# A change to a kernel

A Trainium2 kernel in Tile. Each change is traced through the code before it is run; then its result is given, and at the end why.

## The inputs

From the reference program:

~~~python
kernel_name = 'mk_macaron_d1_jaxref_r4_1d248c'
_drawn_inputs = setup_inputs
def setup_inputs(seed: int=0):
    np.random.seed(seed)
    _w = jnp.asarray
    def _L0_attn_setup():
        import jax, jax.numpy as jnp
        import numpy as np
        import math
        B, S, D = (4, 512, 256)
        H = 16
        HD = D // H
        DL = 64
        LAMBDA_DECAY = 0.01
        key = jax.random.key(seed)
        ks = jax.random.split(key, 8)
        sc = lambda fan_in: 1.0 / math.sqrt(fan_in)
        return {'x': jax.random.normal(ks[0], (B, S, D), dtype=jnp.float32), 'W_q': jax.random.normal(ks[1], (D, D), dtype=jnp.float32) * sc(D), 'W_k': jax.random.normal(ks[2], (D, D), dtype=jnp.float32) * sc(D), 'W_v': jax.random.normal(ks[3], (D, D), dtype=jnp.float32) * sc(D), 'W_o': jax.random.normal(ks[4], (D, D), dtype=jnp.float32) * sc(D), 'W_down_kv': jax.random.normal(ks[5], (D, DL), dtype=jnp.float32) * sc(D), 'W_up_k': jax.random.normal(ks[6], (DL, D), dtype=jnp.float32) * sc(DL), 'W_up_v': jax.random.normal(ks[7], (DL, D), dtype=jnp.float32) * sc(DL)}
    _L0_attn_in = _L0_attn_setup()
    def _L0_ffn_setup():
        import jax, jax.numpy as jnp
        import numpy as np
        EMBED = 256
        NUM_EXPERTS = 8
        TOP_K = 2
        key = jax.random.key(seed)
        ks = jax.random.split(key, 6)
        scale = EMBED ** (-0.5)
        return {'x': jax.random.normal(ks[0], (4, 1024, EMBED), jnp.float32), 'router_w': jax.random.normal(ks[1], (EMBED, NUM_EXPERTS), jnp.float32) * scale, 'router_b': jnp.zeros((NUM_EXPERTS,), jnp.float32), 'we_gate': jax.random.normal(ks[2], (NUM_EXPERTS, EMBED, EMBED), jnp.float32) * scale, 'we_up': jax.random.normal(ks[3], (NUM_EXPERTS, EMBED, EMBED), jnp.float32) * scale, 'we_down': jax.random.normal(ks[4], (NUM_EXPERTS, EMBED, EMBED), jnp.float32) * scale}
    _L0_ffn_in = _L0_ffn_setup()
    _d = {'L0_attn_x': _L0_attn_in['x'], 'L0_attn_W_q': _L0_attn_in['W_q'], 'L0_attn_W_k': _L0_attn_in['W_k'], 'L0_attn_W_v': _L0_attn_in['W_v'], 'L0_attn_W_o': _L0_attn_in['W_o'], 'L0_attn_W_down_kv': _L0_attn_in['W_down_kv'], 'L0_attn_W_up_k': _L0_attn_in['W_up_k'], 'L0_attn_W_up_v': _L0_attn_in['W_up_v'], 'L0_ffn_router_w': _L0_ffn_in['router_w'], 'L0_ffn_router_b': _L0_ffn_in['router_b'], 'L0_ffn_we_gate': _L0_ffn_in['we_gate'], 'L0_ffn_we_up': _L0_ffn_in['we_up'], 'L0_ffn_we_down': _L0_ffn_in['we_down']}
    _x0 = _d['L0_attn_x']
    _d['L0_attn_x'] = jax.random.normal(jax.random.fold_in(jax.random.key(seed), 1), (16, 1024, 256), dtype=_x0.dtype)
    del _x0
    return _d
def setup_inputs(seed=0):
    import zlib
    import numpy as np
    out = dict(_drawn_inputs(seed))
    spreads = {'L0_ffn_router_b': (0.0, 0.1)}
    factors = {}
    for name, (base, spread) in spreads.items():
        noise = np.random.default_rng([zlib.crc32(name.encode()), seed]).standard_normal(out[name].shape)
        drawn = base * np.exp(spread * noise) if base else spread * noise
        out[name] = jnp.asarray(drawn.astype(out[name].dtype))
    for name, factor in factors.items():
        out[name] = (out[name] * factor).astype(out[name].dtype)
    return out
~~~

## The kernel

This version passes the check below. Parts that the changes do not touch are left out, as marked.

~~~python
from collections import deque
from contextlib import ExitStack
import numpy as np
import concourse.bass as bass
import concourse.tile as tile
from concourse import mybir
from concourse.bass import IndirectOffsetOnAxis, ds
F32 = mybir.dt.float32
F32R = mybir.dt.float32r
I32 = mybir.dt.int32
AF = mybir.ActivationFunctionType
ALU = mybir.AluOpType
AX = mybir.AxisListType
PSUM = bass.MemoryType.PSUM
DRAM = bass.MemoryType.DRAM
PE = mybir.EngineType.PE
P = 128
D = 256
E = 8
S = 1024
H = 16
HD = 16
LAM = 0.01
EPS = 1e-5
VW = HD + 1
def constants():
    k = np.arange(P)
    nt = ntiles(max(CHUNKS))
    ti = np.broadcast_to(np.arange(nt, dtype=np.float32)[None, :, None], (1, nt, E)).reshape(1, nt * E)
    i = np.arange(S, dtype=np.float64) - S // 2
    tab = np.stack([np.exp(LAM * i), np.exp(-LAM * i)])
    dd = np.exp(-2 * LAM * np.maximum(k[:, None] - k[None, :], 0))
    c = np.arange(2 * S - P)
    return {
        "c_ident": np.eye(P, dtype=np.float32),
        "c_tri": (k[:, None] < k[None, :]).astype(np.float32),
        "c_ti": np.ascontiguousarray(ti),
        "c_decay": tab.astype(np.float32),
        "c_diag": dd.astype(np.float32),
        "c_toep": (np.exp(-LAM * np.abs(k[:, None] - (c[None, :] - (S - P)))) / 16).astype(np.float32),
        "c_blk": (k[:, None] // HD == k[None, :] // HD).astype(np.float32),
    }
class InOrder:
    def __init__(self, tc, eng):
        self.tc, self.eng = tc, eng
    def __getattr__(self, nm):
        f = getattr(self.eng, nm)
        def g(*a, **k):
            r = f(*a, **k)
            self.tc.keep_in_program_order(r)
            return r
        return g
def ntiles(ct):
    return (2 * ct) // P + E - 1
class Moe:
    def __init__(self, tc, ctx, ins, chunks, tag, xs, ys):
        self.tc, self.nc, self.ins, self.chunks, self.tag = tc, tc.nc, ins, chunks, tag
        self.xs, self.ys = xs, ys
        self.info = {}
        nc = tc.nc
        self.pe, self.ve, self.ac, self.gp = (InOrder(tc, e) for e in (nc.tensor, nc.vector, nc.scalar, nc.gpsimd))
        mk = lambda n, b, **k: ctx.enter_context(tc.tile_pool(name=n + tag, bufs=b, **k))
        self.cp = mk("cp", 1)
        self.px = mk("px", 5)
        self.pn = mk("pn", 9)
        self.pr = mk("pr", 2)
        self.p3 = mk("p3", 3)
        self.p4 = mk("p4", 4)
        self.pc = mk("pc", 2)
        self.ps_t = mk("ps_t", 3, space=PSUM)
        self.ps_g = mk("ps_g", 2, space=PSUM)
        self.ps_y = mk("ps_y", 1, space=PSUM)
        self.ps_r = mk("ps_r", 2, space=PSUM)
        cp = self.cp
        t = tag
        self.ident = cp.tile([P, P], F32, name="ident" + t)
        nc.sync.dma_start(self.ident, ins["c_ident"])
        self.tri = cp.tile([P, P], F32, name="tri" + t)
        nc.sync.dma_start(self.tri, ins["c_tri"])
        self.ones = cp.tile([P, P], F32, name="ones" + t)
        nc.vector.memset(self.ones, 1.0)
        self.rw = cp.tile([P, 2, E], F32, name="rw" + t)
        nc.sync.dma_start(self.rw, ins["L0_ffn_router_w"].rearrange("(k p) e -> p k e", p=P))
        self.rb = cp.tile([P, E], F32, name="rb" + t)
        nc.sync.dma_start(self.rb, ins["L0_ffn_router_b"].unsqueeze(0).to_broadcast([P, E]))
        nt = ins["c_ti"].shape[1] // E
        self.ti = cp.tile([1, nt, E], F32, name="ti" + t)
        nc.sync.dma_start(self.ti.rearrange("p n e -> p (n e)"), ins["c_ti"])
        self.desc = cp.tile([P, E], F32, name="desc" + t)
        for e in range(E):
            nc.vector.memset(self.desc[:, e : e + 1], float(E - e))
        self.mhalf = cp.tile([P, 4], F32, name="mhalf" + t)
        nc.vector.memset(self.mhalf, -0.5)
        self.W1 = cp.tile([P, E, 2, 2, 512], F32R, name="W1" + t)
        self.W2 = cp.tile([P, E, 2, 2, D], F32R, name="W2" + t)
    def load_weights(self):
        nc = self.nc
        ins = self.ins
        W1f = self.W1.rearrange("p e h k n -> p (e h k n)")
        W2f = self.W2.rearrange("p e h k n -> p (e h k n)")
        self.W1f, self.W2f = W1f, W2f
        for e in range(E):
            wa = self.pn.tile([P, 4, D], F32, name="xn" + self.tag)
            for j, nm in enumerate(("L0_ffn_we_gate", "L0_ffn_we_up")):
                nc.scalar.dma_start(
                    wa.rearrange("p (k j) n -> p k j n", j=2)[:, :, j, :], ins[nm][e].rearrange("(k p) n -> p k n", p=P)
                )
            wb = self.pn.tile([P, 4, D], F32, name="xn" + self.tag)
            nc.scalar.dma_start(wb[:, 0:2], ins["L0_ffn_we_down"][e].rearrange("(k p) n -> p k n", p=P))
            for src, dst in (
                (wa.rearrange("p (k j) n -> p k (j n)", j=2), self.W1[:, e]),
                (wb[:, 0:2], self.W2[:, e]),
            ):
                self.ac.activation(dst[:, 0], src, AF.Copy)
                self.ve.tensor_tensor(dst[:, 1], src, dst[:, 0].bitcast(F32), ALU.subtract)
            yield
    def n_route(self, c):
        return self.chunks[c][1] // 256 + 8
    def routed(self, c, xin):
        yield from self.route(c, xin)
        yield from self.slots(c)
    def n_routed(self, c):
        return self.n_route(c) + 14
    def n_scatter(self, c):
        return self.chunks[c][1] // 128
    def n_combine(self, c):
        return self.chunks[c][1] // 128 + 5
    def route(self, c, xin):
        nc = self.nc
        c0, ct = self.chunks[c]
        G = ct // P
        t = self.tag
        MG = max(n for _, n in self.chunks) // P
        lg = self.pr.tile([P, MG, E], F32, name="lg" + t)[:, :G]
        xts, xns, mvs, rss, xTs = {}, [], {}, {}, {}
        def load(u):
            r0 = c0 + (u // 2) * 512
            xts[u] = self.px.tile([P, 2, D], F32, name="xt" + t)
            nc.sync.dma_start(xts[u], xin[r0 : r0 + 512, :].rearrange("(p a) d -> p a d", a=4)[:, (u % 2) * 2 : (u % 2) * 2 + 2])
        def stats(u):
            st = self.p3.tile([P, 2, 6], F32, name="st" + t)
            mv = self.p4.tile([P, 2, 2], F32, name="mv" + t)
            for a in range(2):
                self.ve.bn_stats(st[:, a], xts[u][:, a])
                self.ve.bn_aggr(mv[:, a], st[:, a])
            ve = self.p4.tile([P, 2], F32, name="ve" + t)
            self.ve.tensor_scalar(ve, mv[:, :, 1], EPS, None, ALU.add)
            rs = self.p4.tile([P, 2], F32, name="rs" + t)
            self.gp.tensor_tensor(rs, ve, self.mhalf[:, :2], ALU.pow)
            mvs[u], rss[u] = mv, rs
        def norm(u):
            if u % 2 == 0:
                xns.append(self.pn.tile([P, 4, D], F32, name="xn" + t))
            mv, rs = mvs.pop(u), rss.pop(u)
            for a in range(2):
                self.ve.tensor_scalar(
                    xns[-1][:, (u % 2) * 2 + a], xts[u][:, a], mv[:, a, 0:1], rs[:, a : a + 1], ALU.subtract, ALU.mult
                )
        def trans(u):
            tp = self.ps_t.tile([P, 4, P], F32, name="tp" + t)
            for a in range(2):
                for k in range(2):
                    self.pe.transpose(tp[:, a * 2 + k], xns[u // 2][:, (u % 2) * 2 + a, k * P : k * P + P], self.ident)
            xTs[u] = self.p3.tile([P, 4, P], F32, name="xT" + t, bufs=3)
            self.ac.activation(xTs[u], tp, AF.Copy)
        def logits(u):
            xT = xTs.pop(u)
            lp = self.ps_r.tile([P, 2, E], F32, name="lp" + t, tag="rr" + t)
            for a in range(2):
                for k in range(2):
                    self.pe.matmul(lp[:, a], xT[:, a * 2 + k], self.rw[:, k], start=(k == 0), stop=(k == 1), skip_group_check=True)
            self.ve.tensor_tensor(lg[:, u * 2 : u * 2 + 2], lp, self.rb.unsqueeze(1).to_broadcast([P, 2, E]), ALU.add)
        self.info[c] = (lg, xns)
        yield from pipe(ct // 256, [(load, 0), (stats, 2), (norm, 4), (trans, 5), (logits, 7)])
    def slots(self, c):
        nc, tc = self.nc, self.tc
        ct = self.chunks[c][1]
        G = ct // P
        NT = ntiles(ct)
        t = self.tag
        pr = self.pr
        MG = max(n for _, n in self.chunks) // P
        MNT = ntiles(max(n for _, n in self.chunks))
        lg, xns = self.info[c]
        V = self.ve
        f3 = lambda nm, tag=None: pr.tile([P, MG, E], F32, name=nm + t, tag=(tag or nm) + t, bufs=1)[:, :G]
        f2 = lambda nm, dt=F32, b=1: pr.tile([P, MG], dt, name=nm + t, bufs=b)[:, :G]
        f1 = lambda nm, dt=F32: pr.tile([P, E], dt, name=nm + t, bufs=1)
# ... lines 189 to 193 left out
        for j in range(2):
# ... lines 195 to 202 left out
            V.tensor_tensor(o, eq, bc(fm), ALU.is_equal)
            oh.append(o)
            ms.append(m)
            if j == 0:
                l2 = f3("l2")
                V.scalar_tensor_tensor(l2, o, -3.0e38, lg, ALU.mult, ALU.add)
                src = l2
            yield
        dm = f2("dm")
        V.tensor_tensor(dm, ms[1], ms[0], ALU.subtract)
        ex = f2("ex")
        self.ac.activation(ex, dm, AF.Exp)
        den = f2("den")
        V.tensor_scalar(den, ex, 1.0, 2.0, ALU.add, ALU.mult)
        w1 = f2("w1", F32, 4)
        w2 = f2("w2", F32, 4)
        V.reciprocal(w1, den)
        V.tensor_tensor(w2, w1, ex, ALU.mult)
        ohs = f3("ohs")
        V.tensor_tensor(ohs, oh[0], oh[1], ALU.add)
        yield
        pre = self.ps_r.tile([P, MG, E], F32, name="pre" + t, tag="rr" + t)[:, :G]
        self.pe.matmul(pre, self.tri, ohs, start=True, stop=True)
        cnt = self.ps_r.tile([P, MG, E], F32, name="cnt" + t, tag="rr" + t)[:, :G]
# ... lines 227 to 233 left out
        while s < G:
            a, b = sc[cur], sc[1 - cur]
            V.tensor_copy(b[:, :s], a[:, :s])
            V.tensor_tensor(b[:, s:], a[:, s:], a[:, : G - s], ALU.add)
            cur = 1 - cur
            s *= 2
            yield
        inc = sc[cur]
        pos = f3("pos")
        V.tensor_tensor(pos, inc, cs, ALU.subtract)
        V.tensor_tensor(pos, pos, pre, ALU.add)
        ni = f1("ni", I32)
        V.tensor_scalar(ni, inc[:, G - 1], float(P - 1), None, ALU.add)
        ni2 = f1("ni2", I32)
        V.tensor_single_scalar(ni2, ni, 7, ALU.arith_shift_right)
# ... lines 249 to 251 left out
        for j, s in enumerate((1, 2, 4)):
            a, b = ca[j], ca[j + 1]
            V.tensor_copy(b[:, :s], a[:, :s])
            V.tensor_tensor(b[:, s:], a[:, s:], a[:, : E - s], ALU.add)
        end = ca[3]
        base = f1("base")
        V.tensor_tensor(base, end, tl, ALU.subtract)
        V.tensor_scalar(base, base, float(P), None, ALU.mult)
        V.tensor_tensor(pos, pos, bg(base), ALU.add)
        yield
        sl = []
        for j in range(2):
            pj = f3("pj", "eq")
            V.tensor_tensor(pj, oh[j], pos, ALU.mult)
            sf = f2("sf")
            V.tensor_reduce(sf, pj, AX.X, ALU.add)
            si = f2(f"slot{j}", I32, 4)
            V.tensor_copy(si, sf)
            sl.append(si)
            yield
        cmp = pr.tile([1, MNT, E], F32, name="cmp" + t, bufs=1)[:, :NT]
        V.tensor_tensor(cmp, self.ti[:, :NT], end[0:1].unsqueeze(1).to_broadcast([1, NT, E]), ALU.is_ge)
        ef = pr.tile([1, MNT], F32, name="ef" + t, bufs=1)[:, :NT]
        V.tensor_reduce(ef, cmp, AX.X, ALU.add)
        ei = pr.tile([1, MNT, 2], I32, name="ei" + t, bufs=3)[:, :NT]
        V.tensor_scalar(ei[:, :, 0], ef, float(E - 1), 2048.0, ALU.min, ALU.mult)
        V.tensor_scalar(ei[:, :, 1], ef, float(E - 1), 1024.0, ALU.min, ALU.mult)
        yield
        self.info[c] = (sl, w1, w2, ei, xns)
    def scatter(self, c):
        nc, tc = self.nc, self.tc
        ct = self.chunks[c][1]
        sl, xns = self.info[c][0], self.info[c][4]
        xs = self.xs[c % 2]
        grp = f"sc{self.tag}{c}"
        first = True
        for g in range(ct // 512):
            for a in range(4):
                for j in range(2):
                    col = g * 4 + a
                    r = nc.gpsimd.indirect_dma_start(
                        out=xs[0 : ntiles(ct) * P, :],
                        out_offset=IndirectOffsetOnAxis(ap=sl[j][:, col : col + 1], axis=0),
                        in_=xns[g][:, a, :],
                        in_offset=None,
                    )
                    if not first:
                        tc.declare_no_dep(r.ins, group=grp, reason="slots are distinct")
                    tc.add_to_no_dep_group(grp, r.ins)
                    first = False
                yield
    def experts(self, c):
        nc = self.nc
        t = self.tag
        _, ct = self.chunks[c]
        NT = ntiles(ct)
        ei = self.info[c][3]
# ... lines 309 to 311 left out
        def load(i):
            n = min(2, NT - i)
            x = self.p3.tile([P, 2, D], F32, name="xe" + t, bufs=2)
            nc.sync.dma_start(x[:, :n], xs[i * P : (i + n) * P, :].rearrange("(a p) d -> p a d", p=P))
            for j in range(n):
                xl[i + j] = x[:, j]
        def split(src, nm):
            hi = self.p3.tile([P, 2, P], F32R, name=nm + "h" + t, bufs=2)
            lo = self.p3.tile([P, 2, P], F32R, name=nm + "l" + t, bufs=2)
            self.ac.activation(hi, src, AF.Copy)
            self.ve.tensor_tensor(lo, src, hi.bitcast(F32), ALU.subtract)
            return hi, lo
        def tpx(i):
            tp = self.ps_t.tile([P, 4, P], F32, name="tp" + t)[:, :2]
            x = xl.pop(i)
            for k in range(2):
                self.pe.transpose(tp[:, k], x[:, k * P : k * P + P], self.ident)
            st[i] = [split(tp, "x")]
        def mm(ps, hl, wf, off, n):
            hi, lo = hl
            seq = [(hi, 0, 0), (hi, 0, 1), (hi, 1, 0), (hi, 1, 1), (lo, 0, 0), (lo, 0, 1)]
            for q, (s, w, k) in enumerate(seq):
                self.pe.matmul(
                    ps, s[:, k], wf[:, ds(off + (w * 2 + k) * n, n)], start=(q == 0), stop=(q == 5)
                )
        def gu(i):
            o1 = regs[i, 0]
            ps = self.ps_g.tile([P, 512], F32, name="gu" + t)
            mm(ps, st[i][0], self.W1f, o1, 512)
            sg = self.p3.tile([P, D], F32, name="sg" + t)
            self.ac.activation(sg, ps[:, :D], AF.Silu)
            self.ve.tensor_tensor(sg, ps[:, D:], sg, ALU.mult)
            st[i].append(sg)
        def tph(i):
            tp = self.ps_t.tile([P, 4, P], F32, name="tp" + t)[:, :2]
            for k in range(2):
                self.pe.transpose(tp[:, k], st[i][1][:, k * P : k * P + P], self.ident)
            st[i].append(split(tp, "h"))
        def dn(i):
            o2 = regs[i, 1]
            ps = self.ps_y.tile([P, D], F32, name="yp" + t)
            mm(ps, st[i][2], self.W2f, o2, D)
            y = self.p3.tile([P, D], F32, name="y" + t)
            self.ac.activation(y, ps, AF.Copy)
            nc.sync.dma_start(ys[i * P : (i + 1) * P, :], y)
            del st[i]
# ... lines 358 to 360 left out
        def rl(i):
            for j in range(2):
                regs[i, j] = nc.values_load(
                    ei[0:1, i, j : j + 1], engines=[PE], min_val=0, max_val=7 * (2048, 1024)[j],
                    skip_runtime_bounds_check_because="the expert number is clamped on chip")
        for i in range(-1, NT + 2):
            if i % 2 == 1 and i + 3 < NT:
# ... lines 368 to 375 left out
            if 0 <= i - 2 < NT:
                dn(i - 2)
            yield
    def combine(self, c, xin, xout):
        nc = self.nc
        t = self.tag
        c0, ct = self.chunks[c]
        sl, w1, w2 = self.info[c][:3]
        ys = self.ys[c % 2]
        xts, yts = {}, {}
        def gather(n):
            if n % 2 == 0:
                r0 = c0 + (n // 4) * 512
                xts[n // 2] = self.pc.tile([P, 2, D], F32, name="xc" + t, bufs=4)
                nc.sync.dma_start(xts[n // 2], xin[r0 : r0 + 512, :].rearrange("(p a) d -> p a d", a=4)[:, n % 4 : n % 4 + 2])
            for j in range(2):
                yts[n, j] = self.pc.tile([P, D], F32, name=f"yt{j}" + t, bufs=6)
                self.gp.indirect_dma_start(
                    out=yts[n, j][:, :], out_offset=None, in_=ys[0 : ntiles(ct) * P, :],
                    in_offset=IndirectOffsetOnAxis(ap=sl[j][:, n : n + 1], axis=0),
                )
        def add(n):
            xt = xts[n // 2]
            for j, w in enumerate((w1, w2)):
                self.ve.scalar_tensor_tensor(xt[:, n % 2], yts.pop((n, j)), w[:, n : n + 1], xt[:, n % 2], ALU.mult, ALU.add)
            if n % 2 == 1:
                r0 = c0 + (n // 4) * 512
                o = xout[r0 : r0 + 512, :].rearrange("(p a) d -> p a d", a=4)
                nc.sync.dma_start(o[:, n % 4 - 1 : n % 4 + 1], xt)
        yield from pipe(ct // P, [(gather, 0), (add, 5)])
def pipe(n, stages):
    for i in range(n + stages[-1][1]):
        for f, lag in reversed(stages):
            if 0 <= i - lag < n:
                f(i - lag)
        yield
def drain(gen):
    for _ in gen:
        pass
def weave(main, n, others):
    done = [0] * len(others)
    for i, _ in enumerate(main):
        f = (i + 1) / n
        for k, (g, m, a, b) in enumerate(others):
            while done[k] < m * min(1.0, (f - a) / (b - a)):
                done[k] += 1
                next(g, None)
    for g, *_ in others:
        drain(g)
def chain(*gens):
    for g in gens:
        yield from g
def moe(tc, ins, xin, xout, chunks, tag, xs, ys, fresh):
    nc = tc.nc
    with ExitStack() as ctx:
        m = Moe(tc, ctx, ins, chunks, tag, xs, ys)
        n = len(chunks)
        def prefill(k, r0, r1):
            for r in range(r0, r1, 512):
                e = min(512, r1 - r) // P
                nc.sync.dma_start(xs[k][r : r + e * P, :].rearrange("(a p) d -> p a d", p=P), z[:, :e])
        rows = [ntiles(x) * P for _, x in chunks]
        r0 = m.route(0, xin)
        next(r0)
        if fresh:
            z = m.pn.tile([P, 4, D], F32, name="xn" + tag)
            nc.vector.memset(z, 0.0)
            prefill(0, 0, rows[0])
        weave(r0, m.n_route(0), [(m.load_weights(), 8, 0.0, 1.0)])
        drain(m.slots(0))
        weave(m.scatter(0), m.n_scatter(0), [(m.routed(1, xin), m.n_routed(1), 0.0, 1.0)])
        if fresh:
            prefill(1, 0, max(rows[1::2]))
            prefill(0, rows[0], max(rows[0::2]))
        for c in range(n):
            others = []
            if c + 1 < n:
                others.append((m.scatter(c + 1), m.n_scatter(c + 1), 0.0, 0.93))
            if c > 0:
                others.append((m.combine(c - 1, xin, xout), m.n_combine(c - 1), 0.0, 0.93))
            if c + 2 < n:
                others.append((m.routed(c + 2, xin), m.n_routed(c + 2), 0.05, 0.95))
            weave(m.experts(c), ntiles(chunks[c][1]) + 3, others)
        drain(m.combine(n - 1, xin, xout))
class Attn:
    def __init__(self, tc, ctx, ins, nb, xin, xout, tag="B"):
        self.tc, self.nc, self.ins, self.nb, self.xin, self.xout = tc, tc.nc, ins, nb, xin, xout
        nc = tc.nc
        self.pe = InOrder(tc, nc.tensor)
        mk = lambda n, b, **k: ctx.enter_context(tc.tile_pool(name=n + tag, bufs=b, **k))
        self.cp = cp = mk("cp", 1)
        self.t1 = mk("t1", 1)
        self.t2 = mk("t2", 2)
        self.pp = mk("pp", 6)
        self.dp = mk("dp", 2, space=DRAM)
        self.ps_s = mk("ps_s", 3, space=PSUM)
        self.ps_o = mk("ps_o", 1, space=PSUM)
        self.ps_m = mk("ps_m", 1, space=PSUM)
        L = lambda n: ins["L0_attn_" + n]
        self.ident = cp.tile([P, P], F32, name="identB")
        nc.sync.dma_start(self.ident, ins["c_ident"])
        self.diag = cp.tile([P, P], F32, name="diagB")
        nc.sync.dma_start(self.diag, ins["c_diag"])
        self.mhalf = cp.tile([P, 2], F32, name="mhalfB")
        nc.vector.memset(self.mhalf, -0.5)
        self.tab = cp.tile([P, 2, S], F32, name="tabB")
        for v in range(2):
            nc.sync.dma_start(self.tab[:, v], ins["c_decay"][1 - v : 2 - v, :].to_broadcast([P, S]))
        def split(dst_h, dst_l, src):
            nc.scalar.activation(dst_h, src, AF.Copy)
            nc.vector.tensor_tensor(dst_l, src, dst_h.bitcast(F32), ALU.subtract)
        def wload(nm, src_ap, shape, scale=None):
            st = self.t1.tile(shape, F32, name="wst", tag="ah")
            nc.sync.dma_start(st, src_ap)
            if scale is not None:
                nc.scalar.mul(st, st, scale)
            hi = cp.tile(shape, F32R, name=nm + "h")
            lo = cp.tile(shape, F32R, name=nm + "l")
            split(hi, lo, st)
            return hi, lo
        r = lambda ap: ap.rearrange("(k p) n -> p k n", p=P)
        self.wq = wload("wq", r(L("W_q")), [P, 2, D], 1.0 / 16)
        self.wo = wload("wo", r(L("W_o")), [P, 2, D])
        self.up = []
        for nm in ("W_up_k", "W_up_v"):
            st = self.t1.tile([P, 2, D], F32, name="wst", tag="ah")[:, 0]
            nc.sync.dma_start(st[0:64], L(nm))
            nc.sync.dma_start(st[64:128], L(nm))
            hi = cp.tile([P, D], F32R, name=nm + "h")
            lo = cp.tile([P, D], F32R, name=nm + "l")
            split(hi, lo, st)
            self.up.append((hi, lo))
        wk = self.t1.tile([P, 2, D], F32, name="wst", tag="ah")
        wv = self.t1.tile([P, 2, D], F32, name="wst2", tag="al")
        nc.sync.dma_start(wk, r(L("W_k")))
        nc.sync.dma_start(wv, r(L("W_v")))
        nc.vector.tensor_tensor(wk, wk, wv, ALU.add)
        wkT = self.t1.tile([P, 2, D], F32, name="wst2", tag="al")
        for m in range(2):
            tp = self.ps_m.tile([P, 512], F32, name="m")
# ... lines 516 to 518 left out
        wd = self.t1.tile([P, 2, 2, 64], F32, name="wd", tag="ah")
        for j in range(2):
            nc.sync.dma_start(wd[:, :, j, :], r(L("W_down_kv")))
        hi = cp.tile([P, 2, P], F32R, name="wlh")
        lo = cp.tile([P, 2, P], F32R, name="wll")
        self.wl = (hi, lo)
        for d in range(2):
            tp = self.ps_m.tile([P, 512], F32, name="m")
# ... lines 527 to 529 left out
        self.V = [cp.tile([P, 8, H, VW], F32, name=f"V{i}") for i in range(2)]
        for v in self.V:
            nc.gpsimd.memset(v[:, :, :, HD : HD + 1], 1.0)
        self.Q = [[cp.tile([P, 2, S], F32R, name=f"Q{i}{a}") for a in range(2)] for i in range(2)]
        self.K = [[cp.tile([P, 2, S], F32R, name=f"K{i}{a}") for a in range(4)] for i in range(2)]
# ... lines 535 to 537 left out
        self.O = self.ps_o.tile([P, 512], F32, name="O")
# ... lines 539 to 541 left out
    def prep(self, b):
        nc, ins = self.nc, self.ins
        dq = self.dp.tile([2, H, HD, 2, S], F32, name="dq")
        dk = self.dp.tile([H, 2, HD, 2, S], F32, name="dk")
        self.st[b] = (dq, dk)
        V = self.V[b % 2]
        mm = self.pe.matmul
        for hf in range(2):
            xT = {}
            xh = self.t1.tile([P, 2, 512], F32R, name="xTh")
            xl = self.t1.tile([P, 2, 512], F32R, name="xTl")
            xs = []
            for t2 in range(2):
                T = hf * 4 + t2 * 2
                x = self.t2.tile([P, 2, D], F32, name="xb")
                r0 = b * S + T * P
                nc.sync.dma_start(x, self.xin[r0 : r0 + 256, :].rearrange("(a p) d -> p a d", p=P))
                stt = self.t2.tile([P, 2, 6], F32, name="stt")
                mv = self.t2.tile([P, 2, 2], F32, name="mv")
# ... lines 561 to 563 left out
                rs = self.t2.tile([P, 2], F32, name="rs")
                nc.vector.tensor_scalar(rs, mv[:, :, 1], EPS, None, ALU.add)
                rs2 = self.t2.tile([P, 2], F32, name="rs2")
                nc.gpsimd.tensor_tensor(rs2, rs, self.mhalf, ALU.pow)
                xs.append((x, mv, rs2))
                yield
            for t2 in range(2):
                x, mv, rs2 = xs[t2]
                for a in range(2):
                    nc.vector.tensor_scalar(x[:, a], x[:, a], mv[:, a, 0:1], rs2[:, a : a + 1], ALU.subtract, ALU.mult)
                tp = self.ps_m.tile([P, 512], F32, name="m").rearrange("p (k a c) -> p k a c", k=2, a=2)
# ... lines 575 to 580 left out
                nc.vector.tensor_tensor(xl[:, :, c], tv, xh[:, :, c].bitcast(F32), ALU.subtract)
                yield
            cols = slice(hf * 512, hf * 512 + 512)
            def rows(ps, dst, m):
                ys = []
                for v in range(2):
                    y = self.t2.tile([P, 512], F32, name="yq")
                    nc.vector.tensor_tensor(y, ps, self.tab[:, v if dst is dq else 1 - v, cols], ALU.mult)
                    ys.append(y)
                for v in range(2):
                    z = self.t2.tile([P, 2, 512], F32R, name="yz")
                    nc.vector.tensor_copy(z[:, 0], ys[v])
                    (nc.gpsimd if v else nc.vector).tensor_tensor(z[:, 1], ys[v], z[:, 0].bitcast(F32), ALU.subtract)
                    if dst is dq:
                        nc.sync.dma_start(
                            dq[:, m * 8 : m * 8 + 8, :, v, cols].rearrange("l h c s -> (h c) l s"), z.bitcast(F32)
# ... lines 597 to 600 left out
            for m in range(2):
                ps = self.ps_m.tile([P, 512], F32, name="m")
# ... lines 603 to 607 left out
                rows(ps, dq, m)
                yield
                yield
            ps = self.ps_m.tile([P, 512], F32, name="m")
            wh, wl = self.wl
# ... lines 613 to 615 left out
            lat = self.t1.tile([P, 512], F32R, name="lat")
            nc.vector.tensor_copy(lat, ps)
            nc.vector.tensor_tensor(lat[64:128], ps[64:128], lat[64:128].bitcast(F32), ALU.subtract)
            yield
            for m in range(2):
                ps = self.ps_m.tile([P, 512], F32, name="m")
                for i in range(2):
                    mm(ps, self.up[0][i][:, m * P : m * P + P], lat, start=(i == 0), stop=(i == 1))
                rows(ps, dk, m)
                yield
                yield
            for t2 in range(2):
                ps = self.ps_m.tile([P, 512], F32, name="m")
# ... lines 629 to 632 left out
                T = hf * 4 + t2 * 2
                nc.vector.tensor_copy(V[:, T : T + 2, :, 0:HD], ps.rearrange("p (a h c) -> p a h c", a=2, h=H))
                yield
    def load(self, b, g):
        nc = self.nc
# ... lines 638 to 650 left out
    def s_unit(self, b, g, hf, T):
# ... lines 652 to 656 left out
        for a in range(2):
            sp = self.ps_s.tile([P, 2, 512], F32, name="s")
# ... lines 659 to 667 left out
            pt = self.pp.tile([P, 2, 512], F32, name="p")
# ... lines 669 to 671 left out
    def av_unit(self, b, g, hf, T, pts):
        nc = self.nc
        V = self.V[b % 2]
        for j in range(4):
            self.pe.matmul(
                self.O[32 * j : 32 * j + VW, :], V[:, T, g * 4 + j, :], pts[j // 2][:, j % 2, :],
                start=(T == 0), stop=(T == 7), skip_group_check=True, tile_position=(0, 32 * j),
            )
    def norm(self, b, g, hf):
        nc = self.nc
        osb = self.t2.tile([P, 512], F32, name="osb")
        nc.vector.tensor_copy(osb, self.O)
        if b not in self.att:
            self.att[b] = self.t1.tile([P, 8, D], F32, name="att")
        att = self.att[b]
        def piece():
            tp = self.ps_m.tile([P, 512], F32, name="m")
            for q in range(4):
                self.pe.transpose(tp[:, q * P : q * P + P], osb[:, q * P : q * P + P], self.ident)
            tv = tp.rearrange("p (q h c) -> p q h c", q=4, h=4)
            rc = self.t2.tile([P, 4, 4], F32, name="rc")
            nc.vector.reciprocal(rc, tv[:, :, :, HD])
            nc.vector.tensor_tensor(
                att[:, hf * 4 : hf * 4 + 4, g * 64 : g * 64 + 64].rearrange("p q (h c) -> p q h c", h=4),
                tv[:, :, :, 0:HD], rc.unsqueeze(3).to_broadcast([P, 4, 4, HD]), ALU.mult,
            )
        return piece
    def finish(self, b):
# ... lines 700 to 702 left out
        for t2 in range(4):
            T = t2 * 2
            tp = self.ps_m.tile([P, 512], F32, name="m")
# ... lines 706 to 708 left out
            ah = self.t1.tile([P, 512], F32R, name="ah", tag="ah")
            al = self.t1.tile([P, 512], F32R, name="al", tag="al")
            nc.vector.tensor_copy(ah, tp)
            nc.vector.tensor_tensor(al, tp, ah.bitcast(F32), ALU.subtract)
            xr = self.t2.tile([P, 2, D], F32, name="xr")
# ... lines 714 to 716 left out
            ps = self.ps_m.tile([P, 512], F32, name="m")
# ... lines 718 to 725 left out
    LAG = 2
    def run(self):
# ... lines 728 to 747 left out
        def av(now):
            b, g, hf, T, pts = pend.popleft()
            self.av_unit(b, g, hf, T, pts)
            if T == 7:
                jobs.append((now + 2, self.norm(b, g, hf)))
                if g == 3 and hf == 1:
                    jobs.append((now + 2, self.finish(b)))
# ... lines 755 to 772 left out
        while step(n + 10):
            pass
def attention(tc, ins, xin, xout, nb):
    with ExitStack() as ctx:
        Attn(tc, ctx, ins, nb, xin, xout).run()
def score_guard(tc, ins, pool):
    nc = tc.nc
    with ExitStack() as c:
        sp = c.enter_context(tc.tile_pool(name="gs", bufs=1))
        pp = c.enter_context(tc.tile_pool(name="gps", bufs=2, space=PSUM))
        L = lambda n: ins["L0_attn_" + n]
        r = lambda ap: ap.rearrange("(k p) n -> p k n", p=P)
        ident = sp.tile([P, P], F32, name="g_id")
        blk = sp.tile([P, P], F32, name="g_blk")
        ones = sp.tile([P, P], F32, name="g_ones")
# ... lines 788 to 791 left out
        for n in ("W_q", "W_k", "W_v"):
            w[n] = sp.tile([P, 2, D], F32, name="g_" + n)
            nc.sync.dma_start(w[n], r(L(n)))
        wd = sp.tile([P, 2, 64], F32, name="g_wd")
        nc.sync.dma_start(wd, r(L("W_down_kv")))
        up = sp.tile([64, 2, D], F32, name="g_up")
# ... lines 798 to 801 left out
        wT = sp.tile([P, 2, D], F32, name="g_wT")
        for m in range(2):
            tp = pp.tile([P, 512], F32, name="gp")
# ... lines 805 to 807 left out
        tp = pp.tile([P, 512], F32, name="gp")
        for m in range(2):
            nc.tensor.matmul(tp[:64, :D], wd[:, m], wT[:, m], start=(m == 0), stop=(m == 1))
        latT = sp.tile([64, D], F32, name="g_latT")
        nc.vector.tensor_copy(latT, tp[:64, :D])
        M = sp.tile([P, 2, 2, D], F32, name="g_M")
        for k in range(2):
            tp = pp.tile([P, 512], F32, name="gp")
            nc.tensor.matmul(tp, latT[:, k * P : k * P + P], up.rearrange("p j n -> p (j n)"), start=True, stop=True)
            nc.vector.tensor_copy(M[:, k].rearrange("p j n -> p (j n)"), tp)
        st = sp.tile([P, 3], F32, name="g_st")
        G = [sp.tile([P, P], F32, name=f"g_G{i}") for i in range(2)]
        for m in range(2):
            ms = slice(m * P, m * P + P)
            for i, a in enumerate((w["W_q"], M[:, :, 0])):
                tp = pp.tile([P, 512], F32, name="gp")
# ... lines 824 to 826 left out
            r1 = sp.tile([P, P], F32, name="g_r1")
            r2 = sp.tile([P, P], F32, name="g_r2")
            for dst, (a, b) in ((r1, (0, 1)), (r2, (1, 0))):
                tp = pp.tile([P, 512], F32, name="gp")
                nc.tensor.matmul(tp[:, :P], G[a], G[b], start=True, stop=True)
                nc.vector.tensor_copy(dst, tp[:, :P])
            nc.vector.tensor_tensor(r1, r1, r2, ALU.mult)
            rs = sp.tile([P, 2], F32, name="g_rs")
            nc.vector.memset(rs, 0.0)
            nc.vector.tensor_reduce(rs[:, 0:1], r1, AX.X, ALU.add)
            tp = pp.tile([P, 512], F32, name="gp")
            nc.tensor.matmul(tp[:, :2], blk, rs, start=True, stop=True)
            nc.vector.tensor_scalar(st[:, m : m + 1], tp[:, 0:1], 250.0, None, ALU.is_le)
        sq = sp.tile([P, 2, D], F32, name="g_sq")
        nc.vector.tensor_tensor(sq, M[:, :, 1], M[:, :, 1], ALU.mult)
        rs = sp.tile([P, 2], F32, name="g_rs")
        nc.vector.memset(rs, 0.0)
        nc.vector.tensor_reduce(rs[:, 0:1], sq.rearrange("p k n -> p (k n)"), AX.X, ALU.add)
        tp = pp.tile([P, 512], F32, name="gp")
        nc.tensor.matmul(tp[:, :2], ones, rs, start=True, stop=True)
        nc.vector.tensor_scalar(st[:, 2:3], tp[:, 0:1], 1.0e10, None, ALU.is_le)
        tp = pp.tile([P, 512], F32, name="gp")
        nc.tensor.matmul(tp[:, :3], ones, st, start=True, stop=True)
        tot = sp.tile([1, 1], F32, name="g_tot")
        nc.vector.tensor_reduce(tot, tp[0:1, :3], AX.X, ALU.add)
        flag = pool.tile([1, 1], I32, name="g_flag")
        nc.vector.tensor_scalar(flag, tot, 3.0 * P - 0.5, None, ALU.is_lt)
    return flag
def general_attention(tc, ins, xin, xout, nb):
    nc = tc.nc
    with ExitStack() as ctx:
        mk = lambda n, b, **k: ctx.enter_context(tc.tile_pool(name=n + "G", bufs=b, **k))
        cp = mk("cp", 1)
        t2 = mk("t2", 2)
        ps = mk("ps", 2, space=PSUM)
        pss = mk("pss", 2, space=PSUM)
        L = lambda n: ins["L0_attn_" + n]
        r = lambda ap: ap.rearrange("(k p) n -> p k n", p=P)
        def ld(nm, shape, src):
            t = cp.tile(shape, F32, name="G_" + nm)
            nc.sync.dma_start(t, src)
            return t
        ident = ld("id", [P, P], ins["c_ident"])
        toep = ld("toep", [P, 2 * S - P], ins["c_toep"])
# ... lines 871 to 874 left out
        mhalf = cp.tile([P, 8], F32, name="G_mh")
        nc.vector.memset(mhalf, -0.5)
        nc.vector.tensor_tensor(wk, wk, wv, ALU.add)
        wT = cp.tile([P, 2, D], F32, name="G_wT")
        for m in range(2):
            tp = ps.tile([P, 512], F32, name="gp")
# ... lines 881 to 883 left out
        wl = cp.tile([P, 2, 64], F32, name="G_wl")
        for d in range(2):
            tp = ps.tile([P, 512], F32, name="gp")
# ... lines 887 to 889 left out
        with tc.For_i(0, nb * S, S) as row:
            x = cp.tile([P, 8, D], F32, name="G_x")
            nc.sync.dma_start(x, xin[ds(row, S), :].rearrange("(t p) d -> p t d", p=P))
            xn = cp.tile([P, 8, D], F32, name="G_xn")
            xnT = cp.tile([P, 2, S], F32, name="G_xnT")
            att = cp.tile([P, 8, D], F32, name="G_att")
            st = cp.tile([P, 8, 6], F32, name="G_st")
            mv = cp.tile([P, 8, 2], F32, name="G_mv")
            ve = cp.tile([P, 8], F32, name="G_ve")
            rs = cp.tile([P, 8], F32, name="G_rs")
            for t in range(8):
                nc.vector.bn_stats(st[:, t], x[:, t])
                nc.vector.bn_aggr(mv[:, t], st[:, t])
            nc.vector.tensor_scalar(ve, mv[:, :, 1], EPS, None, ALU.add)
            nc.gpsimd.tensor_tensor(rs, ve, mhalf, ALU.pow)
            for t in range(8):
                nc.vector.tensor_scalar(xn[:, t], x[:, t], mv[:, t, 0:1], rs[:, t : t + 1], ALU.subtract, ALU.mult)
                tp = ps.tile([P, 512], F32, name="gp")
                for k in range(2):
                    nc.tensor.transpose(tp[:, k * P : k * P + P], xn[:, t, k * P : k * P + P], ident)
                nc.vector.tensor_copy(xnT[:, :, t * P : t * P + P], tp[:, :D].rearrange("p (k c) -> p k c", k=2))
            lat = cp.tile([64, S], F32, name="G_lat")
            for hf in range(2):
                c = slice(hf * 512, hf * 512 + 512)
                tp = ps.tile([P, 512], F32, name="gp")
# ... lines 915 to 917 left out
            with tc.For_i(0, D, HD) as col:
                wq = t2.tile([P, 2, HD], F32, name="G_wq")
                nc.sync.dma_start(wq, r(L("W_q")[:, ds(col, HD)]))
                uk = t2.tile([64, HD], F32, name="G_uk")
                nc.sync.dma_start(uk, L("W_up_k")[:, ds(col, HD)])
                uv = t2.tile([64, HD], F32, name="G_uv")
                nc.sync.dma_start(uv, L("W_up_v")[:, ds(col, HD)])
                q = t2.tile([HD, S], F32, name="G_q")
                k_ = t2.tile([HD, S], F32, name="G_k")
                v = t2.tile([P, 8, HD], F32, name="G_v")
                o = t2.tile([P, 8, HD], F32, name="G_o")
                for hf in range(2):
                    c = slice(hf * 512, hf * 512 + 512)
                    tp = ps.tile([P, 512], F32, name="gp")
# ... lines 932 to 934 left out
                    tp = ps.tile([P, 512], F32, name="gp")
                    nc.tensor.matmul(tp[:HD], uk, lat[:, c], start=True, stop=True)
                    nc.vector.tensor_copy(k_[:, c], tp[:HD])
                for t in range(8):
                    tp = ps.tile([P, 512], F32, name="gp")
                    nc.tensor.matmul(tp[:, :HD], lat[:, t * P : t * P + P], uv, start=True, stop=True)
                    nc.vector.tensor_copy(v[:, t], tp[:, :HD])
                for t in range(8):
                    sc = t2.tile([P, S], F32, name="G_sc")
                    for hf in range(2):
                        c = slice(hf * 512, hf * 512 + 512)
                        tp = pss.tile([P, 512], F32, name="gs")
# ... lines 947 to 949 left out
                    mx = t2.tile([P, 1], F32, name="G_mx")
                    nc.vector.tensor_reduce(mx, sc, AX.X, ALU.max)
                    nc.vector.tensor_scalar(sc, sc, mx, None, ALU.subtract)
                    nc.scalar.activation(sc, sc, AF.Exp)
                    sm = t2.tile([P, 1], F32, name="G_sm")
                    nc.vector.tensor_reduce(sm, sc, AX.X, ALU.add)
                    rc = t2.tile([P, 1], F32, name="G_rc")
                    nc.vector.reciprocal(rc, sm)
                    pt = t2.tile([P, 8, P], F32, name="G_pt")
                    for j in range(2):
                        tp = pss.tile([P, 512], F32, name="gs")
# ... lines 961 to 963 left out
                    op = ps.tile([P, 512], F32, name="gp")
                    for j in range(8):
                        nc.tensor.matmul(op[:, :HD], pt[:, j], v[:, j], start=(j == 0), stop=(j == 7))
                    nc.vector.tensor_scalar(o[:, t], op[:, :HD], rc, None, ALU.mult)
                nc.vector.tensor_copy(att[:, :, ds(col, HD)], o)
            for t in range(8):
                tp = ps.tile([P, 512], F32, name="gp")
                for k in range(2):
                    nc.tensor.transpose(tp[:, k * P : k * P + P], att[:, t, k * P : k * P + P], ident)
                aT = t2.tile([P, 2, P], F32, name="G_aT")
                nc.vector.tensor_copy(aT.rearrange("p k c -> p (k c)"), tp[:, :D])
                tp = ps.tile([P, 512], F32, name="gp")
                for k in range(2):
                    nc.tensor.matmul(tp[:, :D], aT[:, k], wo[:, k], start=(k == 0), stop=(k == 1))
                nc.vector.tensor_tensor(x[:, t], tp[:, :D], x[:, t], ALU.add)
            nc.sync.dma_start(xout[ds(row, S), :].rearrange("(t p) d -> p t d", p=P), x)
CHUNKS = (1024, 2048, 4096, 4096, 3072, 2048)
def spans(sizes):
    out, o = [], 0
    for n in sizes:
        out.append((o, n))
        o += n
    return out
def build(tc, ins, out):
    nc = tc.nc
    nt, nb = out.shape[0], out.shape[0] // S
    with ExitStack() as ctx:
        dp = ctx.enter_context(tc.tile_pool(name="xd", bufs=1, space=DRAM))
        fp = ctx.enter_context(tc.tile_pool(name="fl", bufs=1))
        x1 = dp.tile([nt, D], F32, name="x1")
        x2 = dp.tile([nt, D], F32, name="x2")
        flag = score_guard(tc, ins, fp)
        R = max(ntiles(c) for c in CHUNKS) * P
        xs = [dp.tile([R, D], F32, name=f"xs{i}") for i in range(2)]
        ys = [dp.tile([R, D], F32, name=f"ys{i}") for i in range(2)]
        moe(tc, ins, ins["L0_attn_x"], x1, spans(CHUNKS), "A", xs, ys, True)
        attention(tc, ins, x1, x2, nb)
        rv = nc.values_load(
            flag[0:1, 0:1], min_val=0, max_val=1, skip_runtime_bounds_check_because="it is the result of a comparison"
        )
        with tc.If(rv != 0):
            general_attention(tc, ins, x1, x2, nb)
        moe(tc, ins, x2, out, spans(CHUNKS), "C", xs, ys, False)
_INS = [
    "L0_attn_x", "L0_attn_W_q", "L0_attn_W_k", "L0_attn_W_v", "L0_attn_W_o", "L0_attn_W_down_kv", "L0_attn_W_up_k",
    "L0_attn_W_up_v", "L0_ffn_router_w", "L0_ffn_router_b", "L0_ffn_we_gate", "L0_ffn_we_up", "L0_ffn_we_down",
]
def kernel(**inputs):
    import concourse.bacc as bacc
    from concourse.bass_utils import run_bass_kernel_spmd
    x = np.ascontiguousarray(inputs["L0_attn_x"])
    arrays = {n: np.ascontiguousarray(inputs[n]) for n in _INS}
# ... lines 1016 to 1018 left out
    ins = {
        n: nc.dram_tensor("in_" + n, a.shape, mybir.dt.from_np(a.dtype), kind="ExternalInput").ap()
        for n, a in arrays.items()
    }
    out = nc.dram_tensor("out_x", arrays["L0_attn_x"].shape, F32, kind="ExternalOutput").ap()
    with tile.TileContext(nc) as tc:
        build(tc, ins, out)
    r = run_bass_kernel_spmd(nc, [{"in_" + n: a for n, a in arrays.items()}], core_ids=[0])
    return r.results[0]["out_x"].reshape(x.shape)
~~~

## The check

Each version is built for the chip and then run in the instruction-level simulator with its race detector on. The run must end, and the outputs must be finite and agree with the reference within bounds. A version can fail by a data race, a semaphore race, a deadlock, NaN or inf, wrong values, a read of memory that it has not written, or a refusal by the build. The simulator fills memory that was never written with NaN and refuses most reads of bytes that still belong to an earlier tile. Tile gives a tile its slot at its first write; tiles of one tag take their slots in the order in which the code first writes them, while other ready work may be reordered; a deadlock over slots is found when the kernel is built.

## Change 1, to the kernel above

~~~diff
--- before.py
+++ after.py
@@ -14,6 +14,7 @@
 PSUM = bass.MemoryType.PSUM
 DRAM = bass.MemoryType.DRAM
 PE = mybir.EngineType.PE
+NO_SYNC = mybir.DependencyInfo(mybir.DependencyClass.NoSync, mybir.DependencyReason.DATA)
 P = 128
 D = 256
 E = 8
@@ -42,12 +43,13 @@
     }
 class InOrder:
     def __init__(self, tc, eng):
-        self.tc, self.eng = tc, eng
+        self.tc, self.eng, self.last = tc, eng, None
     def __getattr__(self, nm):
         f = getattr(self.eng, nm)
         def g(*a, **k):
             r = f(*a, **k)
             self.tc.keep_in_program_order(r)
+            self.last = r.ins
             return r
         return g
 def ntiles(ct):
@@ -124,7 +126,7 @@
     def n_scatter(self, c):
         return self.chunks[c][1] // 128
     def n_combine(self, c):
-        return self.chunks[c][1] // 128 + 5
+        return self.chunks[c][1] // 128 + 4
     def route(self, c, xin):
         nc = self.nc
         c0, ct = self.chunks[c]
@@ -295,6 +297,8 @@
                         in_=xns[g][:, a, :],
                         in_offset=None,
                     )
+                    if self.gp.last is not None:
+                        tc.add_manual_dep(r.ins, self.gp.last.name, NO_SYNC, reason="program order")
                     if not first:
                         tc.declare_no_dep(r.ins, group=grp, reason="slots are distinct")
                     tc.add_to_no_dep_group(grp, r.ins)
@@ -389,7 +393,7 @@
                 xts[n // 2] = self.pc.tile([P, 2, D], F32, name="xc" + t, bufs=4)
                 nc.sync.dma_start(xts[n // 2], xin[r0 : r0 + 512, :].rearrange("(p a) d -> p a d", a=4)[:, n % 4 : n % 4 + 2])
             for j in range(2):
-                yts[n, j] = self.pc.tile([P, D], F32, name=f"yt{j}" + t, bufs=6)
+                yts[n, j] = self.pc.tile([P, D], F32, name=f"yt{j}" + t, bufs=5)
                 self.gp.indirect_dma_start(
                     out=yts[n, j][:, :], out_offset=None, in_=ys[0 : ntiles(ct) * P, :],
                     in_offset=IndirectOffsetOnAxis(ap=sl[j][:, n : n + 1], axis=0),
@@ -402,7 +406,7 @@
                 r0 = c0 + (n // 4) * 512
                 o = xout[r0 : r0 + 512, :].rearrange("(p a) d -> p a d", a=4)
                 nc.sync.dma_start(o[:, n % 4 - 1 : n % 4 + 1], xt)
-        yield from pipe(ct // P, [(gather, 0), (add, 5)])
+        yield from pipe(ct // P, [(gather, 0), (add, 4)])
 def pipe(n, stages):
     for i in range(n + stages[-1][1]):
         for f, lag in reversed(stages):
@@ -431,14 +435,14 @@
         m = Moe(tc, ctx, ins, chunks, tag, xs, ys)
         n = len(chunks)
         def prefill(k, r0, r1):
-            for r in range(r0, r1, 512):
-                e = min(512, r1 - r) // P
+            for r in range(r0, r1, 256):
+                e = min(256, r1 - r) // P
                 nc.sync.dma_start(xs[k][r : r + e * P, :].rearrange("(a p) d -> p a d", p=P), z[:, :e])
         rows = [ntiles(x) * P for _, x in chunks]
         r0 = m.route(0, xin)
         next(r0)
         if fresh:
-            z = m.pn.tile([P, 4, D], F32, name="xn" + tag)
+            z = m.p3.tile([P, 2, D], F32, name="xe" + tag, bufs=2)
             nc.vector.memset(z, 0.0)
             prefill(0, 0, rows[0])
         weave(r0, m.n_route(0), [(m.load_weights(), 8, 0.0, 1.0)])
@@ -977,7 +981,7 @@
                     nc.tensor.matmul(tp[:, :D], aT[:, k], wo[:, k], start=(k == 0), stop=(k == 1))
                 nc.vector.tensor_tensor(x[:, t], tp[:, :D], x[:, t], ALU.add)
             nc.sync.dma_start(xout[ds(row, S), :].rearrange("(t p) d -> p t d", p=P), x)
-CHUNKS = (1024, 2048, 4096, 4096, 3072, 2048)
+CHUNKS = (1024, 2048, 3584, 3584, 3584, 2560)
 def spans(sizes):
     out, o = [], 0
     for n in sizes:
~~~

### Trace

1. The hunks in order.
- `NO_SYNC`: a shared DependencyInfo.
- `InOrder`: gains `last`, set to `r.ins` after each wrapped call.
- `n_combine`: +5 becomes +4.
- `scatter`: each scatter DMA gets a NoSync edge to `self.gp.last`.
- `combine`: yt0/yt1 go from 6 to 5 slots, and the `add` lag from 5 to 4.
- `prefill`: 256-row steps; `z` moves from pool `pn` (tag xn, 9 slots) to pool `p3` (tag xe, 2 slots), shape [P,2,D].
- `CHUNKS`: (1024, 2048, 3584, 3584, 3584, 2560). This affects offsets, tile counts, R and the weave ratios.

2. CHUNKS arithmetic. The sum is 1024+2048+3·3584+2560 = 16384, as before. Offsets are 0, 1024, 3072, 6656, 10240 and 13824, all multiples of 512. All sizes divide by 512. ntiles gives 23, 39, 63, 63, 63, 47. `R` = 63·128 = 8064 and `constants()` takes the same maximum, so `self.ti[:, :NT]` fits.

3. Prefill. Rows are 2944, 4992, 8064, 8064, 8064, 6016. In `prefill(0, 0, 2944)` the first trip has e=2, and the last starts at 2816 with e=1, so `z[:, :e]` stays inside two blocks. `prefill(1, 0, 8064)` and `prefill(0, 2944, 8064)` cover the rest. `z` is written by the memset first, and its last reader precedes the `experts` loads in code, so those loads get the second xe slot and then z's slot. The tile shape matches xe's [P,2,D].

4. Combine: do five yt slots suffice? At pipe trip i, the reversed order runs `add(i-4)` and then `gather(i)`. gather(5) needs the slot of n=0, whose add ran on trip 4. The last gather trip has the same distance. `pipe` makes ct/128 + 4 trips, matching `n_combine`. Taken alone, combine is sound.

5. `InOrder.last`. It is an instance attribute set in `__init__`, so `__getattr__` is not called for it. A new Moe for tag "C" starts with None.

6. The scatter edge: `tc.add_manual_dep(r.ins, self.gp.last.name, NO_SYNC, ...)`. The scatter may not be issued before the latest `self.gp` instruction in code order, which is a `pow` in `stats` or a gather. Previously the scatter came from plain `nc.gpsimd` and was free to move ahead of those. Does anything that precedes a scatter in code need that scatter to finish? The xn slots are the place to look, since scatter is the last reader of an xn tile.

7. xn occupancy for c=1. `others` holds scatter(2), combine(0) and routed(3), in that order. Chunk 2 owns 7 xn tiles; chunk 3 writes 7 more; there are 9 slots. Tile j of chunk 3 can be written only after j-1 tiles of chunk 2 are released, that is after 4(j-1) scatter columns.

8. The weave by hand. The main count is 39+3 = 42, so f = k/42. scatter(2) has m=28, b=0.93. routed(3) has m = 14+8+14 = 36 over 0.05 to 0.95.
- Tile j=2 (norm(4), pipe trip 8): first f above 0.25 is 11/42 = 0.262. Scatter stands at 28·0.262/0.93 = 7.9, so 8 columns; 4 are needed. Closed.
- Tile j=3 (norm(6), trip 10): f = 13/42 = 0.3095; scatter 9.3, so 10 columns; 8 are needed. Closed.
- Tile j=4 (norm(8), trip 12): f = 15/42 = 0.357. routed: 36·0.3071/0.9 = 12.29, so 13 nexts, trips 0 to 12. scatter: 10.75, so 11 columns, 0 to 10. Twelve are needed: column 11, the last reader of chunk 2's xns[2], is not yet written in code.

Column 11 is coded on the next main step, f = 16/42 = 0.381 (11.47, so 12).

9. What does column 11 wait for? On trip 12, `pipe` runs reversed: logits(5), trans(7), norm(8), stats(10), load(12). `stats(10)` comes after `norm(8)` and ends in `self.gp.tensor_tensor(rs, ve, self.mhalf[:, :2], ALU.pow)`. On main step 16 the scatter generator runs before combine and routed, so `self.gp.last` is then that pow.

That pow reads `ve`, written by `self.ve.tensor_scalar(ve, mv[:, :, 1], EPS, ...)`. This goes through `self.ve`, which `keep_in_program_order` holds behind norm(8), also a `self.ve.tensor_scalar`.

10. The ring closes:
- norm(8), the first write of chunk 3's fifth xn tile, waits for an xn slot;
- the slot waits for column 11 of scatter(2);
- column 11, by the new edge, waits for pow(10);
- pow(10) waits for the `ve` write of u=10;
- that write is held behind norm(8).

Could another slot come free? The other eight are held by chunk 2 tiles 3 to 6 (cols 12 to 27, all coded later) and chunk 3 tiles 0 to 3, whose scatter runs only at c=2. Chunk 1's tiles and the weight staging are already released, and `z` no longer uses this tag. None is available.

11. Why did the earlier version escape? With 4096-row chunks, code order was inverted too: tile j=7 needed 28 columns with about 17 coded. There, scatters carried no edge to `self.gp`, so column after column could go ahead while the Vector queue stood still. The new edge removes that freedom.

12. For c=0: chunk 1 owns 4 tiles. Chunk 2's tile 5 (f above 0.40) needs 4 columns with 7 coded, and tile 6 (f above 0.45) needs 8 with 8 coded. No ring there, so the build reaches c=1.

13. Partly unseen lines in `slots` and `experts` do not enter this ring; every link is printed. No race or bad value was found in the other hunks.

14. Forecast: the xn ring at chunk 3's fifth tile is certain on any schedule, because slot, edge and program order are all fixed. A slot deadlock is met while the kernel is built, ahead of any simulated result.

Verdict before the run: it deadlocks (chance of passing: 6 in 100).

### Result

The version deadlocked.

~~~text
DeadlockException: Deadlock detected!
Tile xcA_4815 (needed by I-4816, InstDMACopy from kernel.py::394) is waiting for a slot of tag 'xcA' (without tag= or offset=, a tile's tag is its name) of pool 'pcA' (bufs=4); all of that tag's slots are held by xcA_2475, xcA_2764, xcA_3268, xcA_3710.
Tile yt0A_3712 (needed by I-3715, InstDMACopy from kernel.py::50) is waiting for a slot of tag 'yt0A' (without tag= or offset=, a tile's tag is its name) of pool 'pcA' (bufs=5); all of that tag's slots are held by yt0A_2588, yt0A_2766, yt0A_2966, yt0A_3270, yt0A_3499.
Tile yt1A_3716 (needed by I-3719, InstDMACopy from kernel.py::50) is waiting for a slot of tag 'yt1A' (without tag= or offset=, a tile's tag is its name) of pool 'pcA' (bufs=5); all of that tag's slots are held by yt1A_2592, yt1A_2770, yt1A_2970, yt1A_3274, yt1A_3503.
Tile xtA_3446 (needed by I-3447, InstDMACopy from kernel.py::141) is waiting for a slot of tag 'xtA' (without tag= or offset=, a tile's tag is its name) of pool 'pxA' (bufs=5); all of that tag's slots are held by xtA_3069, xtA_3142, xtA_3218, xtA_3303, xtA_3373.
Tile xnA_3360 (needed by I-3361, InstTensorScalarPtr from kernel.py::50) is waiting for a slot of tag 'xnA' (without tag= or offset=, a tile's tag is its name) of pool 'pnA' (bufs=9); all of that tag's slots are held by xnA_1318, xnA_1419, xnA_1562, xnA_1665, xnA_1756, xnA_2774, xnA_2905, xnA_3056, xnA_3205.
Tile xeA_3598 (needed by I-3599, InstDMACopy from kernel.py::319) is waiting for a slot of tag 'xeA' (without tag= or offset=, a tile's tag is its name) of pool 'p3A' (bufs=2); all of that tag's slots are held by xeA_3305, xeA_3448.
If the tiles on a line above must be live at the same time, raise bufs= for their tag or give some of them another tag.
  line 1028, in kernel: with tile.TileContext(nc) as tc:
~~~

## Trying a fix

Steps 8 to 10 found it: xnA_3360 is chunk 3's fifth tile; xnA_1318 to xnA_1756 are chunk 2's tiles 2 to 6. A repair must code the releasing columns before the norms. Ending scatter's weave earlier keeps the new edge and adds no slot.

~~~diff
--- before.py
+++ after.py
@@ -455,5 +455,5 @@
             others = []
             if c + 1 < n:
-                others.append((m.scatter(c + 1), m.n_scatter(c + 1), 0.0, 0.93))
+                others.append((m.scatter(c + 1), m.n_scatter(c + 1), 0.0, 0.6))
             if c > 0:
                 others.append((m.combine(c - 1, xin, xout), m.n_combine(c - 1), 0.0, 0.93))
~~~

At c=1, tiles 4, 5 and 6 of chunk 3 need 12, 16 and 20 columns and find 17, 19 and 22. At c=2 the same needs meet 17, 20 and 22; c=0 and c=3 have room too. Every xn slot is then released by earlier code, so the edge closes no ring. Slot counts stay unchanged. The remaining risk is a later fault that the deadlock hid, such as a race under the new interleaving. Chance of passing: 87 in 100.

The patched version passed the check.

The run confirms that coding the columns before the norms opens the ring: the build completes and the outputs pass, though the patched version was not run on a chip. The patch cures the fault and keeps the edge, the chunk sizes and all slot counts. It gives up spreading the scatters over 0.93 of the experts' steps. The try says that a repair must code the releasing columns before the norms; dropping the edge would also open this ring, so the patch is one repair and not the only one. The 0.6 was tried only as a whole; the run does not show how much of that shift was needed.

## Why change 1 failed

The deciding rule comes from the code: an instruction held in program order behind a first write cannot start before that write has its slot, so a release tied by an edge to such an instruction cannot free that slot. Before the change the scatters had no edge to `self.gp.last`. A column coded after the norm could therefore still run ahead of it and release the tile.

On a chip. The build stops while the instructions are being ordered, so no program exists and nothing reaches a chip.

The trace in hindsight. Right cause; steps 7 to 10 decided it.

Step 12 is false in "needs 4 columns with 7 coded": the first main step past 0.40 is 11/26, where 16·0.423/0.93 = 7.28, so 8 are coded. Step 11's "about 17 coded" is 18: tile 7 is coded at 21/42, where 32·0.5/0.93 = 17.2. Neither moves the finding.

The first result shows chunk 3's fifth `xn` tile waiting, with the nine slots held as step 10 counts them. The message prints no edges, so the ring is read from the printed code, and the patched version shows that earlier scatter columns are enough to open it. No step that decided the case rested on left-out lines.

To carry over. When an added program-order edge makes the instruction that releases a tile follow another instruction, check whether every release that a new tile's first write needs is coded before that write; a release coded later can now wait on work held behind that write.
